# Issuing the first two tap steps of each image's outlook attention ahead of the image loop and at the end of the previous image

A Trainium2 kernel in raw Bass, reviewed for correctness before it was run.

## The reference

~~~python
import numpy as np
import jax
import jax.numpy as jnp
def _softmax(x, axis=-1):
    return jax.nn.softmax(x, axis=axis)
def _gelu(x):
    return jax.nn.gelu(x, approximate=True)
def _silu(x):
    return jax.nn.silu(x)
def _sigmoid(x):
    return jax.nn.sigmoid(x)
def _layernorm(x, axis=-1, eps=1e-05):
    m = jnp.mean(x, axis=axis, keepdims=True)
    v = jnp.var(x, axis=axis, keepdims=True)
    return (x - m) / jnp.sqrt(v + eps)
def _scatter_add(tgt, idx, src, axis=0):
    return tgt.at[idx].add(src)
def _segment_sum(src, seg, n):
    return jax.ops.segment_sum(src, seg, n)
kernel_name = 'mk_conv_preact_d2_conv_nhwc384_r2_4deea0'
def setup_inputs(seed: int=0):
    np.random.seed(seed)
    _w = jnp.asarray
    def _rec_inputs():
        import jax
        import jax.numpy as jnp
        _gk = jax.random.key(seed)
        x = -0.000357 + 1 * jax.random.normal(jax.random.fold_in(_gk, 1), (16, 56, 56, 192), jnp.float32)
        return x
    x = _rec_inputs()
    def _L0_conv_setup():
        import jax, jax.numpy as jnp
        import numpy as np
        DIM = 192
        HEADS = 6
        K = 3
        key = jax.random.key(seed)
        ks = jax.random.split(key, 7)
        B, H, W, C = (16, 56, 56, DIM)
        sc = 1.0 / np.sqrt(C)
        return {'x_map': jax.random.normal(ks[0], (B, H, W, C), dtype=jnp.float32), 'W_attn': jax.random.normal(ks[1], (C, HEADS * K * K), dtype=jnp.float32) * sc, 'b_attn': jax.random.normal(ks[2], (HEADS * K * K,), dtype=jnp.float32) * 0.02, 'W_v': jax.random.normal(ks[3], (C, C), dtype=jnp.float32) * sc, 'b_v': jax.random.normal(ks[4], (C,), dtype=jnp.float32) * 0.02, 'W_proj': jax.random.normal(ks[5], (C, C), dtype=jnp.float32) * sc, 'b_proj': jax.random.normal(ks[6], (C,), dtype=jnp.float32) * 0.02}
    _L0_conv_all = _L0_conv_setup()
    _L0_conv_in = {k: v for k, v in _L0_conv_all.items() if k in ('W_attn', 'b_attn', 'W_v', 'b_v', 'W_proj', 'b_proj')}
    del _L0_conv_all
    def _L1_conv_setup():
        import jax, jax.numpy as jnp
        import numpy as np
        WS = (7, 7)
        SS = (3, 3)
        NH = 12
        C = 192
        def _rel_pos_index(ws):
            ch = np.arange(ws[0])
            cw = np.arange(ws[1])
            coords = np.stack(np.meshgrid(ch, cw, indexing='ij'))
            cf = coords.reshape(2, -1)
            rel = cf[:, :, None] - cf[:, None, :]
            rel = rel.transpose(1, 2, 0)
            rel[:, :, 0] += ws[0] - 1
            rel[:, :, 1] += ws[1] - 1
            rel[:, :, 0] *= 2 * ws[1] - 1
            return rel.sum(-1).reshape(-1)
        def _shift_mask(pad_h, pad_w, ws, ss):
            m = np.zeros((pad_h, pad_w), dtype=np.float32)
            h_sl = [(0, pad_h - ws[0]), (pad_h - ws[0], pad_h - ss[0]), (pad_h - ss[0], pad_h)]
            w_sl = [(0, pad_w - ws[1]), (pad_w - ws[1], pad_w - ss[1]), (pad_w - ss[1], pad_w)]
            cnt = 0
            for h0, h1 in h_sl:
                for w0, w1 in w_sl:
                    m[h0:h1, w0:w1] = cnt
                    cnt += 1
            m = m.reshape(pad_h // ws[0], ws[0], pad_w // ws[1], ws[1])
            m = m.transpose(0, 2, 1, 3).reshape(-1, ws[0] * ws[1])
            diff = m[:, None, :] - m[:, :, None]
            return np.where(diff != 0, -100.0, 0.0).astype(np.float32)
        key = jax.random.key(seed)
        ks = jax.random.split(key, 6)
        B, H, W = (32, 56, 56)
        nbias = (2 * WS[0] - 1) * (2 * WS[1] - 1)
        return {'x': jax.random.normal(ks[0], (B, H, W, C), jnp.float32), 'qkv_weight': jax.random.normal(ks[1], (3 * C, C), jnp.float32) * 0.02, 'qkv_bias': jnp.zeros((3 * C,), jnp.float32), 'proj_weight': jax.random.normal(ks[2], (C, C), jnp.float32) * 0.02, 'proj_bias': jnp.zeros((C,), jnp.float32), 'rel_pos_bias_table': jax.random.normal(ks[3], (nbias, NH), jnp.float32) * 0.02}
    _L1_conv_all = _L1_conv_setup()
    _L1_conv_in = {k: v for k, v in _L1_conv_all.items() if k in ('qkv_weight', 'qkv_bias', 'proj_weight', 'proj_bias', 'rel_pos_bias_table')}
    del _L1_conv_all
    return {'x': x, 'L0_conv_W_attn': _L0_conv_in['W_attn'], 'L0_conv_b_attn': _L0_conv_in['b_attn'], 'L0_conv_W_v': _L0_conv_in['W_v'], 'L0_conv_b_v': _L0_conv_in['b_v'], 'L0_conv_W_proj': _L0_conv_in['W_proj'], 'L0_conv_b_proj': _L0_conv_in['b_proj'], 'L1_conv_qkv_weight': _L1_conv_in['qkv_weight'], 'L1_conv_qkv_bias': _L1_conv_in['qkv_bias'], 'L1_conv_proj_weight': _L1_conv_in['proj_weight'], 'L1_conv_proj_bias': _L1_conv_in['proj_bias'], 'L1_conv_rel_pos_bias_table': _L1_conv_in['rel_pos_bias_table']}
def reference(x, L0_conv_W_attn, L0_conv_b_attn, L0_conv_W_v, L0_conv_b_v, L0_conv_W_proj, L0_conv_b_proj, L1_conv_qkv_weight, L1_conv_qkv_bias, L1_conv_proj_weight, L1_conv_proj_bias, L1_conv_rel_pos_bias_table):
    import jax
    import jax.numpy as jnp
    def _L0_conv_ref(x_map, W_attn, b_attn, W_v, b_v, W_proj, b_proj):
        import jax, jax.numpy as jnp
        import numpy as np
        DIM = 192
        HEADS = 6
        K = 3
        B, H, W, C = x_map.shape
        k, heads = (K, HEADS)
        hd = C // heads
        pad = k // 2
        a = x_map @ W_attn + b_attn
        a = jax.nn.softmax(a.reshape(B, H * W, heads, k * k), axis=-1)
        v = x_map @ W_v + b_v
        vp = jnp.pad(v, ((0, 0), (pad, pad), (pad, pad), (0, 0)))
        patches = jnp.stack([vp[:, i:i + H, j:j + W, :] for i in range(k) for j in range(k)], axis=3)
        patches = patches.reshape(B, H * W, k * k, heads, hd)
        y = jnp.einsum('bpKhd,bphK->bphd', patches, a)
        y = y.reshape(B, H, W, C)
        return y @ W_proj + b_proj
    def _L1_conv_ref(x, qkv_weight, qkv_bias, proj_weight, proj_bias, rel_pos_bias_table):
        import jax, jax.numpy as jnp
        import numpy as np
        WS = (7, 7)
        SS = (3, 3)
        NH = 12
        C = 192
        def _rel_pos_index(ws):
            ch = np.arange(ws[0])
            cw = np.arange(ws[1])
            coords = np.stack(np.meshgrid(ch, cw, indexing='ij'))
            cf = coords.reshape(2, -1)
            rel = cf[:, :, None] - cf[:, None, :]
            rel = rel.transpose(1, 2, 0)
            rel[:, :, 0] += ws[0] - 1
            rel[:, :, 1] += ws[1] - 1
            rel[:, :, 0] *= 2 * ws[1] - 1
            return rel.sum(-1).reshape(-1)
        def _shift_mask(pad_h, pad_w, ws, ss):
            m = np.zeros((pad_h, pad_w), dtype=np.float32)
            h_sl = [(0, pad_h - ws[0]), (pad_h - ws[0], pad_h - ss[0]), (pad_h - ss[0], pad_h)]
            w_sl = [(0, pad_w - ws[1]), (pad_w - ws[1], pad_w - ss[1]), (pad_w - ss[1], pad_w)]
            cnt = 0
            for h0, h1 in h_sl:
                for w0, w1 in w_sl:
                    m[h0:h1, w0:w1] = cnt
                    cnt += 1
            m = m.reshape(pad_h // ws[0], ws[0], pad_w // ws[1], ws[1])
            m = m.transpose(0, 2, 1, 3).reshape(-1, ws[0] * ws[1])
            diff = m[:, None, :] - m[:, :, None]
            return np.where(diff != 0, -100.0, 0.0).astype(np.float32)
        b, h, w, c = x.shape
        n = WS[0] * WS[1]
        hd = c // NH
        pad_h, pad_w = (h, w)
        nW = pad_h // WS[0] * (pad_w // WS[1])
        idx = jnp.asarray(_rel_pos_index(WS))
        rpb = rel_pos_bias_table[idx].reshape(n, n, NH).transpose(2, 0, 1)
        xs = jnp.roll(x, shift=(-SS[0], -SS[1]), axis=(1, 2))
        xw = xs.reshape(b, pad_h // WS[0], WS[0], pad_w // WS[1], WS[1], c)
        xw = xw.transpose(0, 1, 3, 2, 4, 5).reshape(b * nW, n, c)
        qkv = xw @ qkv_weight.T + qkv_bias
        qkv = qkv.reshape(b * nW, n, 3, NH, hd).transpose(2, 0, 3, 1, 4)
        q, k, v = (qkv[0], qkv[1], qkv[2])
        attn = jnp.einsum('wmqd,wmkd->wmqk', q * hd ** (-0.5), k)
        attn = attn + rpb[None]
        mask = jnp.asarray(_shift_mask(pad_h, pad_w, WS, SS))
        attn = attn.reshape(b, nW, NH, n, n) + mask[None, :, None]
        attn = attn.reshape(b * nW, NH, n, n)
        attn = jax.nn.softmax(attn, axis=-1)
        out = jnp.einsum('wmqk,wmkd->wqmd', attn, v).reshape(b * nW, n, c)
        out = out @ proj_weight.T + proj_bias
        out = out.reshape(b, pad_h // WS[0], pad_w // WS[1], WS[0], WS[1], c)
        out = out.transpose(0, 1, 3, 2, 4, 5).reshape(b, pad_h, pad_w, c)
        out = jnp.roll(out, shift=(SS[0], SS[1]), axis=(1, 2))
        return out
    def _gn(v, G=32, eps=1e-05):
        B_, H_, W_, C_ = v.shape
        g = v.reshape(B_, H_, W_, G, C_ // G)
        m = jnp.mean(g, axis=(1, 2, 4), keepdims=True)
        s = jnp.var(g, axis=(1, 2, 4), keepdims=True)
        return ((g - m) / jnp.sqrt(s + eps)).reshape(v.shape)
    def _ln_c(v, eps=1e-06):
        m = jnp.mean(v, axis=-1, keepdims=True)
        s = jnp.var(v, axis=-1, keepdims=True)
        return (v - m) / jnp.sqrt(s + eps)
    def _ln_t(v, eps=1e-05):
        m = jnp.mean(v, axis=-1, keepdims=True)
        s = jnp.var(v, axis=-1, keepdims=True)
        return (v - m) / jnp.sqrt(s + eps)
    def _to_tokens(v):
        B_, H_, W_, C_ = v.shape
        return v.reshape(B_, H_ * W_, C_)
    def _from_tokens(t, like):
        return t.reshape(like.shape)
    x = x + _L0_conv_ref(_gn(x), L0_conv_W_attn, L0_conv_b_attn, L0_conv_W_v, L0_conv_b_v, L0_conv_W_proj, L0_conv_b_proj)
    x = x + _L1_conv_ref(_gn(x), L1_conv_qkv_weight, L1_conv_qkv_bias, L1_conv_proj_weight, L1_conv_proj_bias, L1_conv_rel_pos_bias_table)
    return x
_drawn_inputs = setup_inputs
def setup_inputs(seed=0):
    import zlib
    import numpy as np
    out = dict(_drawn_inputs(seed))
    spreads = {'L1_conv_qkv_bias': (0.0, 0.281), 'L1_conv_proj_bias': (0.0, 0.1)}
    factors = {'L0_conv_b_attn': 8.0,
     'L0_conv_b_v': 2.795,
     'L0_conv_b_proj': 2.988,
     'L1_conv_qkv_weight': 4.194,
     'L1_conv_rel_pos_bias_table': 38.793}
    for name, (base, spread) in spreads.items():
        noise = np.random.default_rng([zlib.crc32(name.encode()), seed]).standard_normal(out[name].shape)
        drawn = base * np.exp(spread * noise) if base else spread * noise
        out[name] = jnp.asarray(drawn.astype(out[name].dtype))
    for name, factor in factors.items():
        out[name] = (out[name] * factor).astype(out[name].dtype)
    return out
~~~

## The kernel before

This version passed the check below.

Parts that the change does not touch are left out, as marked.

~~~python
from contextlib import ExitStack
import numpy as np
import concourse.bass as bass
from concourse import mybir
F32 = mybir.dt.float32
BF16 = mybir.dt.bfloat16
ALU = mybir.AluOpType
ACT = mybir.ActivationFunctionType
AX = mybir.AxisListType
B, H, W, C = 16, 56, 56, 192
HALF = C // 2
EPS = 1e-5
GROUP = C // 32
NP = B // 2
T = 3
LO, HI = slice(0, 64), slice(64, 128)
ORDER = (0, 2, 1)
V_ORDER, P_ORDER = (0, 1, 2), (2, 0, 1)
OHEADS, KK = 6, 9
LOGITS = OHEADS * KK
SPLITS = 3
TH = 4
QK = TH * KK
HK = LOGITS // 2
ROWS = 8
CHUNKS = H // ROWS
LAST = CHUNKS - 1
CT = ROWS * W
TT = 112
NT = CT // TT
SOFT = NT * 2 * LOGITS
SLOTS = 8
MERGES = 4
PADD = KK - 1 - MERGES
OPS = (((0, 0), (0, 1)), ((1, 0), (1, 1)), ((0, 2), (1, 2)), ((2, 0), (2, 1)), ((3, 0), (3, 1)),
       ((2, 2), (3, 2)), ((4, 0), (4, 1)), ((5, 0), (5, 1)), ((4, 2), (5, 2)), ((6, 0), (6, 1)),
       ((7, 0), (7, 1)), ((6, 2), (7, 2)), ((8, 0), (8, 1)), ((8, 2),))
NOPS = len(OPS)
LAST_OP = [max(n for n, op in enumerate(OPS) if any(kk == k for kk, _ in op)) for k in range(KK)]
TAIL, EARLY = 7, 4
SLOT_OF = (0, 1, 2, 3, 4, 5, 6, 7, 3)
FREED = {0: 1, 2: 1, 3: 2, 4: 3, 6: 4}
WS, SHIFT = 7, 3
NH, HD = 12, 16
NW = W // WS
N = WS * WS
RT = NW * N
PAIRS = NW // 2
SLOT = 64
HP = NH // 2
NTAB = 2 * WS - 1
XP = W + SHIFT
STEPS = 2 * PAIRS
AHEAD = 2
SOFTS = 2 * AHEAD
TURNS = NW * PAIRS
QUERIES = SLOT + N
EDGE = 3 * N + SLOT
ONE = 16
R0, R1, R2 = 4, 5, 6
Y_BANK, SOFT_BANK, FIRST_BANK, NEXT_BANK = 7, 7, 3, 4
V_BANK = 4
COLUMN = ((0, 2, 1), (1, 0, 2))
ROW_ORDER, ROW_BANKS = (0, 1, 2), (R0, R2, R1)
OTOK = [min(TT, RT - TT * t) for t in range(NT)]
STORES = [NW + (t == (H - SHIFT - WS * (NW - 1)) // 2) for t in range(NT)]
def mixer(nc, x, wa, ba, wv, bv, wp, bp, wqkv, bqkv, wo, bo, table, sel_in, gmat_in, mask_in, out):
    ctx = ExitStack()
    with ctx:
        def sb(name, shape, dt=F32):
            return ctx.enter_context(nc.sbuf_tensor(name, shape, dt))
        def sem(name):
            return ctx.enter_context(nc.semaphore(name))
# ... lines 74 to 110 left out
        S_BYTES, U_BYTES, Z_BYTES = 22656, 40896, 53760
# ... lines 112 to 141 left out
        P = ctx.enter_context(nc.psum_tensor("P", [128, 8, 512], F32))
# ... lines 143 to 184 left out
        NW_IN, NLIN, NGM, NSEL, NBIAS = 4, 12, 10, 6, 26
        col = lambda v: v.rearrange("(p a) -> p a", a=1)
        @block.sync
        def _(sp):
# ... lines 189 to 240 left out
            with sp.Fori(0, NP) as i:
# ... lines 242 to 245 left out
                def spread(w, h):
                    R = NW * i + w
# ... lines 248 to 254 left out
                def store(w, t):
                    R = NW * i + w
# ... lines 257 to 283 left out
            for slot in range(2):
                sp.wait_ge(x_in[slot], ONE + 32 * (4 - slot) * (NP + 1))
        @block.tensor
        def _(pe):
            mm, turn = nc.tensor.matmul, nc.tensor.transpose
            def wide(banks, w, col, src, n, start=True):
                a, b = P[:, banks[0], 0:n], P[:, banks[1], 0:n]
                mm(a, w[LO, 1, col:col + 128], src[LO, 1], start=start, stop=False)
                mm(b, w[HI, 1, col + 64:col + 192], src[HI, 1], start=start, stop=False)
                first = mm(a, w[:, 0, col:col + 128], src[:, 0], start=False, stop=True)
                return first, mm(b, w[:, 2, col + 64:col + 192], src[:, 2], start=False, stop=True)
            def middle(bank, w, col, k, src, n):
                mm(P[:, bank, 0:n], mid[:, k, :], src[:, 1], start=True, stop=False)
                mm(P[LO, bank, 0:n], w[:, 0, col + 128:col + 192], src[:, 0], start=False, stop=True)
                return mm(P[HI, bank, 0:n], w[:, 2, col:col + 64], src[:, 2], start=False, stop=True)
            GROUPS = (((0, 0), (4, 1)), ((1, 1), (3, 0), (6, 2)), ((2, 2), (5, 1)))
            def over_group(j, dst, src):
                for n, (block, k) in enumerate(GROUPS[j]):
                    last = mm(dst, gm[:, block, :], src(k), start=(n == 0), stop=(n == len(GROUPS[j]) - 1))
# ... lines 303 to 322 left out
            def logits_part(G, part, bank):
                if part == 0:
                    pe.wait_ge(xn_ok, ONE + T * (G + 1))
                    pe.wait_ge(a_kept, ONE + 2 * G)
                    mm(P[LO, bank, 0:CT], wa_s[:, 0, :], xn[:, 0, :], start=True, stop=False)
                    mm(P[HI, bank, 0:CT], wa_s[:, 2, :], xn[:, 2, :], start=True, stop=False)
# ... lines 329 to 354 left out
                for t in range(NT):
                    last = turn(P[0:TT, bank, t * 128:(t + 1) * 128], lg[:, t * TT:(t + 1) * TT], ident[:])
                last.then_inc(l_turned, 1)
            def turn_weights(G, part, bank):
                pe.wait_ge(sp_low, ONE + G + 1)
                dst = P[0:QK * SPLITS, bank, :].bitcast(BF16)
                for n, j in enumerate((0, 1) if part == 0 else (2,)):
                    for t in range(NT):
                        last = turn(dst[:, n * CT + t * TT:n * CT + (t + 1) * TT],
                                    halves[:, t * T + j, :, :].rearrange("p s k -> p (s k)")[:, 1::2],
                                    identb[0:TT, 0:TT])
                last.then_inc(a_turned, 1)
            pe.wait_ge(idents, 3)
            for c in range(CHUNKS):
                pe.wait_ge(x_in[c % 2], ONE + 32 * (c // 2 + 1))
                for j in range(T):
                    pe.wait_ge(x_kept, ONE + T * (c - 1) + j + 1)
                    turn_x(c, j, j)
                if c == 0:
                    pe.wait_ge(w_in, 16 * NW_IN)
                    for b in range(8):
                        src = wn[:, b, :] if b < 6 else wno[:, b - 6, :]
                        if b >= 4:
                            pe.wait_ge(w_kept, b - 3)
                        for j in range(T):
# ... lines 380 to 388 left out
            values_wide(0)
            pe.wait_ge(mid_ok, 9)
            values_middle(0)
            turn_logits(0, FIRST_BANK)
            pe.wait_ge(w_kept, 8)
            pe.wait_ge(bias_in, 16 * NBIAS)
            wide((4, 6), wot, 0, bias[:, 4, :].unsqueeze(2), 1)
            middle(5, wot, 0, 2, bias[:, 4, :].unsqueeze(2), 1).then_inc(bout_mm, 1)
            turn_weights(0, 0, FIRST_BANK)
            pe.wait_ge(a_kept, ONE + 1)
            turn_weights(0, 1, FIRST_BANK)
            pe.wait_ge(w_cast, 1)
            with pe.Fori(0, NP) as i:
                G0 = CHUNKS * i
                def reps(c, n):
                    G = G0 + c
                    if n == 0:
                        pe.wait_ge(a_kept, ONE + 2 * G + 1)
                    if n == 2:
                        pe.wait_ge(a_kept, ONE + 2 * G + 2)
                    pe.wait_ge(prod_ok, ONE + NOPS * G + n - 1)
                    for b, (k, j) in enumerate(OPS[n]):
                        col = (c % 2) * T * CT + j * CT
                        last = mm(P[:, 2 * (n % 2) + b, 0:CT], sel[:, k, :], at[:, col:col + CT],
                                  start=True, stop=True)
                    last.then_inc(rep_mm, 1)
                def residual(c, j):
                    mm(P[:, V_BANK + j, 0:CT], ident[:], xa[:, j, c * ROWS:(c + 1) * ROWS, 0:W],
                       start=True, stop=False)
                def project_halves(c):
                    if c < LAST:
                        pe.wait_ge(padd_ok, ONE + PADD * (G0 + c + 1))
                    else:
                        pe.wait_ge(tail_ok, ONE + TAIL * i + 5)
                    mm(P[:, V_BANK, 0:CT], wp_s[LO, 1, 0:128], y0[LO, 1, :], start=False, stop=False)
                    mm(P[:, V_BANK + 2, 0:CT], wp_s[HI, 1, 64:192], y0[HI, 1, :], start=False, stop=False)
                def project_outer(j):
                    col = 64 if j else 0
# ... lines 427 to 437 left out
                def prepare(c, n):
                    G = G0 + c
# ... lines 440 to 443 left out
                    elif n == 2:
                        pe.wait_ge(a_kept, ONE + 2 * G + 2)
                        pe.wait_ge(x1_kept, ONE + T * (G - 1 if c else G))
                        values_halves(V_BANK)
# ... lines 448 to 458 left out
                    elif n == 13:
                        if c > 0:
                            pe.wait_ge(x1_kept, ONE + T * (G - 1) + 2)
                        else:
                            pe.wait_ge(v_kept, ONE + T * (G + 2))
                        turn_weights(G + 1, 1, V_BANK)
                def project(c, n):
                    G = G0 + c
                    if n == 7:
                        if c < LAST:
                            pe.wait_ge(v_kept, ONE + T * (G + 1) + 1)
                        pe.wait_ge(x1_kept, ONE + T * (G - 1))
                        residual(c - 1, 0)
                    elif n == 8:
                        if c < LAST:
                            pe.wait_ge(v_kept, ONE + T * (G + 1) + 3)
                        residual(c - 1, 2)
                        residual(c - 1, 1)
# ... lines 477 to 489 left out
                        last.then_inc(g_mean, 1)
                def group_moments(part):
                    pe.wait_ge(e_sq, ONE + 2 * i + part + 1)
                    for j in range(T):
                        mine = [g for g in GROUPS[j] if (g[1] == 1) == (part == 1)]
                        for n, (block, k) in enumerate(mine):
                            last = mm(P[:, j, 0:2], gm[:, block, :], gd[:, k, :],
                                      start=(part == 0 and n == 0), stop=(part == 1))
                    if part == 1:
                        last.then_inc(g_var, 1)
                def outlook(c):
                    for n in range(NOPS):
                        reps(c, n)
                        if c < LAST:
                            prepare(c, n)
                        elif n in (4, 5, 6):
                            estimate(n - 4)
                        elif n not in (7, 8, 9, 10, 12):
                            if n == 11:
                                pe.wait_ge(e_kept, ONE + i + 1)
                            stay_warm(2, SOFT_BANK)
                        if c > 0:
                            project(c, n)
                        elif n >= 8 and n not in (11, 13):
                            pe.wait_ge(v_kept, ONE + T * (G0 + 2))
                            stay_warm(2, V_BANK)
                pe.wait_ge(v_kept, ONE + T * (G0 + 1))
                for c in range(CHUNKS):
                    outlook(c)
                c = CHUNKS - 1
                pe.wait_ge(x1_kept, ONE + T * (G0 + c))
                for j in ORDER:
                    residual(c, j)
                stay_warm(8, SOFT_BANK)
                project_halves(c)
                pe.wait_ge(tail_ok, ONE + TAIL * i + 6)
                project_outer(0)
                pe.wait_ge(tail_ok, ONE + TAIL * i + 7)
                project_outer(2)
# ... lines 529 to 545 left out
                def first_queries(banks, bank, n):
# ... lines 547 to 550 left out
                    middle(bank, wt, 0, 0, src, n).then_inc(qh_mm, 1)
                def begin(banks, bank, w, col, src, n, freed=None):
                    a, b = P[:, banks[0], 0:n], P[:, banks[1], 0:n]
                    mm(P[LO, bank, 0:n], w[:, 0, col + 128:col + 192], src[:, 0], start=True, stop=False)
# ... lines 555 to 559 left out
                    return mm(a, w[:, 0, col:col + 128], src[:, 0], start=False, stop=True)
                def end(banks, bank, w, col, k, src, n):
                    b = P[:, banks[1], 0:n]
                    second = mm(P[:, bank, 0:n], mid[:, k, :], src[:, 1], start=False, stop=True)
# ... lines 564 to 594 left out
                def scores(w, p):
                    D = TURNS * i + PAIRS * w + p
# ... lines 597 to 616 left out
                def turn_probs(w, p):
                    D = TURNS * i + PAIRS * w + p
# ... lines 619 to 627 left out
                def attend(w, p):
                    R = NW * i + w
                    D = PAIRS * R + p
# ... lines 631 to 658 left out
                def between(w, p):
                    R = NW * i + w
# ... lines 661 to 692 left out
                def y_bank_free(w, p):
                    R = NW * i + w
# ... lines 695 to 699 left out
                def after(w, p):
                    R = NW * i + w
# ... lines 702 to 739 left out
                def last_row():
                    w, Gn = NW - 1, CHUNKS * (i + 1)
                    R = NW * i + w
# ... lines 743 to 800 left out
                R = NW * i + w
                pe.wait_ge(p_kept, ONE + 2 * TURNS * (i + 1))
                values_wide(0)
                pe.wait_ge(ot_kept, ONE + NT * (R - 1) + 2)
                turn_out(w - 1, 2, R2)
                turn_out(w - 1, 3, R1)
                values_middle(0)
                turn_weights(Gn, 0, NEXT_BANK)
                pe.wait_ge(ot_kept, ONE + NT * R)
                begin_out(w, (R1, R2), Y_BANK)
                pe.wait_ge(a_kept, ONE + 2 * Gn + 1)
                turn_weights(Gn, 1, NEXT_BANK)
                end_out(w, (R1, R2), Y_BANK)
                turn_out(w, 0, R1)
                turn_out(w, 1, R2)
                turn_out(w, 2, Y_BANK)
                pe.wait_ge(ot_kept, ONE + NT * R + 1)
                turn_out(w, 3, R1)
        @block.scalar
        def _(act):
            go = nc.scalar.activation
            def load_table(n, func):
                act.wait_ge(g_table, ONE + n)
                go(table_t[:], eps_s[:], func).then_inc(g_table, 1)
            def deviation(g, bank):
                act.wait_ge(g_var, ONE + g + 1)
                go(gstd[:], P[:, bank, T:2 * T], ACT.Sqrt, bias=eps_s[:]).then_inc(g_std, 1)
            def keep_x(image, c, j, bank):
                act.wait_ge(x_turned, ONE + T * (CHUNKS * image + c) + j + 1)
# ... lines 830 to 841 left out
            def keep_values(G, c, n, j, bank):
                act.wait_ge(v_mm, ONE + T * G + n + 1)
                go(vpad[:, j, c * ROWS + 1:(c + 1) * ROWS + 1, 1:W + 1],
                   P[:, bank + j, 0:CT].rearrange("p (r n) -> p r n", n=W), ACT.Identity,
                   bias=bias[:, 0, j:j + 1]).then_inc(v_kept, 1)
            def exps(G, bank):
                act.wait_ge(s_sub, ONE + G + 1)
# ... lines 849 to 853 left out
            def keep_weights(G, c, part, bank):
                act.wait_ge(a_turned, ONE + 2 * G + part + 1)
                act.wait_ge(rep_mm, ONE + NOPS * (G if c == 0 else G - 1))
                n = CT if part else 2 * CT
                to = (c % 2) * T * CT + part * 2 * CT
                go(at[:, to:to + n], P[0:QK * SPLITS, bank, :].bitcast(BF16)[:, 0:n], ACT.Copy).then_inc(a_kept, 1)
            for c in range(CHUNKS):
                for j in range(T):
                    keep_x(0, c, j, j)
                if c == 0:
                    for b in range(8):
# ... lines 865 to 867 left out
                        dst = wt[:, :, b * HALF:(b + 1) * HALF] if b < 6 else wot[:, :, (b - 6) * HALF:(b - 5) * HALF]
                        go(dst, src, ACT.Copy, scale=scale).then_inc(w_kept, 1)
            act.wait_ge(zeroed, 4)
            load_table(0, ACT.Sqrt)
# ... lines 872 to 876 left out
            keep_logits(0, FIRST_BANK)
            act.wait_ge(border_ok, ONE + 1)
            keep_values(0, 0, 0, ORDER[0], 0)
            keep_values(0, 0, 1, ORDER[1], 0)
# ... lines 881 to 889 left out
            with act.Fori(0, NP) as i:
                G0 = CHUNKS * i
                def keep_x1(c, n):
                    j = P_ORDER[n] if c < LAST else ORDER[n]
                    act.wait_ge(o_mm, ONE + T * (G0 + c) + n + 1)
                    go(xa[:, j, c * ROWS:(c + 1) * ROWS, 0:W],
                       P[:, V_BANK + j, 0:CT].rearrange("p (r n) -> p r n", n=W), ACT.Identity,
                       bias=bias[:, 1, j:j + 1]).then_inc(x1_kept, 1)
                def outlook(c):
                    G = G0 + c
# ... lines 900 to 955 left out
                def keep_window_values(w, h, m, bank):
                    R = NW * i + w
# ... lines 958 to 964 left out
                def exp_step(w, p, m):
                    S = 2 * (TURNS * i + PAIRS * w + p) + m
# ... lines 967 to 969 left out
                def keep_probs(w, p, m):
                    D = TURNS * i + PAIRS * w + p
# ... lines 972 to 976 left out
                def keep_out(w, t, bank):
                    R = NW * i + w
# ... lines 979 to 1105 left out
        def _(dve):
# ... lines 1107 to 1120 left out
            def deviate(g, bank):
                dve.wait_ge(g_agg, ONE + T * (g + 1))
                dve.wait_ge(g_mean, ONE + g + 1)
                tt(gdev[:], mv[:, :, 0], P[:, bank, 0:T], ALU.subtract).then_inc(g_dev, 1)
                nc.vector.tensor_copy(gmean[:], P[:, bank, 0:T]).then_inc(g_dev, 1)
                dve.wait_ge(g_dev, ONE + 3 * g + 2)
                tt(gdev[:], gdev[:], gdev[:], ALU.mult).then_inc(g_dev, 1)
                dve.wait_ge(g_dev, ONE + 3 * g + 3)
                tt(gsq[:], gdev[:], mv[:, :, 1], ALU.add).then_inc(g_sq, 1)
            def coefficients(g):
                dve.wait_ge(g_std, ONE + g + 1)
                nc.vector.reciprocal(ga[:], gstd[:]).then_inc(g_rstd, 1)
                dve.wait_ge(g_rstd, ONE + g + 1)
                nc.vector.scalar_tensor_tensor(out=gb[:], in0=gmean[:], scalar=-1.0, in1=ga[:],
                                               op0=ALU.mult, op1=ALU.mult).then_inc(g_ready, 1)
            by_head = lambda ap: ap.rearrange("p (n k) -> p n k", k=KK)
            by_image = lambda ap, k: ap.rearrange("p (n h k) -> p n h k", h=OHEADS, k=k)
# ... lines 1138 to 1143 left out
            def soft_shift(G, bank):
                dve.wait_ge(s_max, ONE + G + 1)
                dve.wait_ge(s_exp, ONE + G)
                tt(by_image(ssh[:], KK), logit(bank),
                   most.unsqueeze(3).to_broadcast([TT, 2 * NT, OHEADS, KK]), ALU.subtract).then_inc(s_sub, 1)
            def soft_sum(G, bank):
                dve.wait_ge(s_exp, ONE + G + 1)
# ... lines 1151 to 1153 left out
            def soft_split(G, step, bank):
                if step == 0:
# ... lines 1156 to 1158 left out
                    tt(comb[:, :, 0, :].rearrange("p n (h k) -> p n h k", h=TH),
                       P[0:TT, bank, 0:SOFT].rearrange("p (n h k) -> p n h k", h=TH, k=KK),
                       heads(srec[:]).unsqueeze(3).to_broadcast([TT, NT * T, TH, KK]), ALU.mult).then_inc(s_norm, 1)
                else:
                    dve.wait_ge(s_back, ONE + 2 * G + step)
# ... lines 1164 to 1176 left out
            dve.wait_ge(sel_in_sb, 16 * NSEL)
            nc.vector.tensor_copy(sel[:].rearrange("p k n -> p (k n)"), self32[:]).then_inc(w_cast, 1)
            dve.wait_ge(bias_in, 16 * NBIAS)
            ts(qb[:], bias[:, 2, :], HD ** -0.5, None, ALU.mult).then_inc(wscaled, 1)
            dve.wait_ge(me_ok, 1)
            tt(kb[:], bias[:, 3, :].unsqueeze(2).to_broadcast([128, T, 2]),
               me[:].unsqueeze(1).to_broadcast([128, T, 2]), ALU.mult).then_inc(wscaled, 1)
            dve.wait_ge(rel_in, 16 * (1 + 2 * WS))
            for v in range(4):
                tt(relb[:, v, :].rearrange("p (h k) -> p h k", h=NH),
                   rel_raw[:, ::-1, :].rearrange("p k h -> p h k"),
                   mask_s[:, v, :].unsqueeze(1).to_broadcast([128, NH, N]), ALU.add).then_inc(rel_ok, 1)
            soft_max(0, FIRST_BANK)
            soft_shift(0, FIRST_BANK)
# ... lines 1191 to 1193 left out
            dve.wait_ge(bout_mm, 1)
            tt(bout[:], P[:, 4:7, 0], bias[:, 5, :], ALU.add).then_inc(bout_ok, 1)
            dve.wait_ge(rel_ok, 4)
            dve.wait_ge(bout_ok, 1)
            def tap_rows(c, k, j):
                di, dj = k // 3, k % 3
                return vpad[:, j, c * ROWS + di:(c + 1) * ROWS + di, dj:dj + W]
            def two_taps(c, k):
                one, two = tap_rows(c, k, 2), tap_rows(c, k + 1, 2)
                return bass.AP(tensor=one.tensor, offset=one.offset,
                               ap=[one.ap[0], [two.offset - one.offset, 2], *one.ap[1:]])
            by_row = lambda ap: ap.rearrange("p b (r n) -> p b r n", n=W)
            with dve.Fori(0, NP) as i:
                G0 = CHUNKS * i
                def stat_x1(c, n):
                    j = P_ORDER[n] if c < LAST else ORDER[n]
                    dve.wait_ge(x1_kept, ONE + T * (G0 + c) + n + 1)
                    nc.vector.bn_stats(stats[:, j, c, :], xa[:, j, c * ROWS:(c + 1) * ROWS, 0:W]).then_inc(x1_stat, 1)
                def product(c, n):
                    G = G0 + c
                    op = OPS[n]
                    (k, j), (top, _) = op[0], op[-1]
                    slot = SLOT_OF[k]
                    if k == KK - 1:
                        if c < LAST:
                            dve.wait_ge(merged[1], 16 * (G + 1))
                    elif k in FREED:
                        dve.wait_ge(padd_ok, ONE + PADD * (G - 1) + FREED[k])
                    if top in (1, 5) and c > 0:
                        dve.wait_ge(merged[top // 2], 16 * G)
                    elif top == 7 and c > 0:
                        dve.wait_ge(merged[3], 16 * ((CHUNKS - 1) * i + c))
                    if k == 6 and j == 0 and c < CHUNKS - 1:
                        dve.wait_ge(v_kept, ONE + T * (G + 2))
                    if j == 0:
                        di, dj = k // 3, k % 3
                        dst = prod[:, slot, 0:2, :]
                        val = vpad[:, 0:2, c * ROWS + di:(c + 1) * ROWS + di, dj:dj + W]
                    else:
                        dst = prod[:, slot:slot + len(op), 2, :]
                        val = two_taps(c, k) if len(op) == 2 else tap_rows(c, k, 2).unsqueeze(1)
                    dve.wait_ge(rep_mm, ONE + NOPS * G + n + 1)
                    b = 2 * (n % 2)
                    if k == KK - 1 and c == LAST:
                        tt(by_row(P[:, b:b + len(op), 0:CT]), by_row(P[:, b:b + len(op), 0:CT]), val, ALU.mult
                           ).then_inc(prod_ok, 1)
                        return
                    tt(by_row(dst), by_row(P[:, b:b + len(op), 0:CT]), val, ALU.mult).then_inc(prod_ok, 1)
                def outlook(c):
                    G = G0 + c
                    more = c < CHUNKS - 1
                    for n in range(NOPS):
                        product(c, n)
                        if c >= 2 and n in (0, 5, 10):
                            stat_x1(c - 2, n // 5)
                        if c == LAST and n == 2:
                            dve.wait_ge(x1_stat, ONE + T * (G0 + EARLY))
                            nc.vector.memset(fence[:], 0.0)
                            for j in range(T):
                                nc.vector.bn_aggr(mv[:, j, :], stats[:, j, 0:EARLY, :].rearrange("p c s -> p (c s)")
                                                  ).then_inc(e_agg, 1)
                        elif c == LAST and n == 8:
                            dve.wait_ge(g_mean, ONE + 2 * i + 2)
                            nc.vector.tensor_copy(mu0[:], P[:, SOFT_BANK, 0:T]).then_inc(e_kept, 1)
                        if more:
# ... lines 1259 to 1266 left out
                def finish_last():
                    G = G0 + LAST
                    six, seven = prod[:, SLOT_OF[6], :, :], prod[:, SLOT_OF[7], :, :]
                    two, one = P[:, 0:2, 0:CT], P[:, 2, 0:CT]
                    dve.wait_ge(prod_ok, ONE + NOPS * (G + 1) - 1)
                    tt(two, two, seven[:, 0:2, :], ALU.add).then_inc(tail_ok, 1)
                    dve.wait_ge(prod_ok, ONE + NOPS * (G + 1))
                    tt(one, one, seven[:, 2, :], ALU.add).then_inc(tail_ok, 1)
                    dve.wait_ge(tail_ok, ONE + TAIL * i + 1)
                    tt(two, two, six[:, 0:2, :], ALU.add).then_inc(tail_ok, 1)
                    dve.wait_ge(tail_ok, ONE + TAIL * i + 2)
                    tt(one, one, six[:, 2, :], ALU.add).then_inc(tail_ok, 1)
                    dve.wait_ge(o_mm, ONE + T * G)
                    dve.wait_ge(padd_ok, ONE + PADD * (G + 1))
                    for j in (1, 0, 2):
                        dve.wait_ge(tail_ok, ONE + TAIL * i + (3 if j < 2 else 4))
                        tt(y0[:, j, :], P[:, j, 0:CT], psum_p[:, j, :], ALU.add).then_inc(tail_ok, 1)
                def deviations(part):
                    n, tiles = 2 * i + part, slice(1, 2) if part else slice(0, T, 2)
                    dve.wait_ge(g_agg, ONE + T * (2 * i + 1) + 2 + part)
                    if part == 0:
                        dve.wait_ge(e_kept, ONE + i + 1)
                    tt(gd[:, tiles, 0], mv[:, tiles, 0], mu0[:, tiles], ALU.subtract).then_inc(e_dev, 1)
                    dve.wait_ge(e_dev, ONE + 2 * n + 1)
                    tt(gdev[:, tiles], gd[:, tiles, 0], gd[:, tiles, 0], ALU.mult).then_inc(e_dev, 1)
                    dve.wait_ge(e_dev, ONE + 2 * n + 2)
                    tt(gd[:, tiles, 1], gdev[:, tiles], mv[:, tiles, 1], ALU.add).then_inc(e_sq, 1)
                def moments():
                    g = 2 * i + 1
                    mean, square = (P[:, 0:T, e] for e in range(2))
                    dve.wait_ge(g_var, ONE + g + 1)
                    nc.vector.tensor_copy(gmean[:], mean).then_inc(g_two, 1)
                    dve.wait_ge(g_two, ONE + 3 * i + 1)
                    tt(gdev[:], gmean[:], gmean[:], ALU.mult).then_inc(g_two, 1)
                    dve.wait_ge(g_two, ONE + 3 * i + 2)
                    tt(gsq[:], square, gdev[:], ALU.subtract).then_inc(g_two, 1)
                    tt(gmean[:], gmean[:], mu0[:], ALU.add).then_inc(g_dev, 3)
                    dve.wait_ge(g_dev, ONE + 3 * g + 3)
                dve.wait_ge(v_kept, ONE + T * (G0 + 1))
                dve.wait_ge(border_ok, ONE + i + 1)
                dve.wait_ge(ot_mm, ONE + NT * NW * i)
                for c in range(CHUNKS):
                    outlook(c)
                finish_last()
                for n in range(T):
                    stat_x1(LAST - 1, n)
                for n, j in enumerate(ORDER):
                    stat_x1(LAST, n)
                    dve.wait_ge(x1_stat, ONE + T * (G0 + LAST) + n + 1)
                    nc.vector.memset(fence[:], 0.0)
                    nc.vector.bn_aggr(mv[:, j, :], stats[:, j, :, :].rearrange("p c s -> p (c s)")).then_inc(g_agg, 1)
                    if n > 0:
                        deviations(n - 1)
# ... lines 1320 to 1323 left out
                for j in (1, 2):
                    rows = xa[:, j, SHIFT:SHIFT + WS, SHIFT:XP].rearrange("p r (w c) -> p w r c", c=WS)
                    ts(xw[:, 0, j, :].rearrange("p (w r c) -> p w r c", r=WS, c=WS), rows,
                       ga[:, j:j + 1], gb[:, j:j + 1], ALU.mult, ALU.add).then_inc(xw_first, 1)
                def first_keys_kept(w):
                    dve.wait_ge(k_mm, ONE + T * (NW * i + w) + 1)
# ... lines 1330 to 1333 left out
                def score_bias(w, p, m):
                    D = TURNS * i + PAIRS * w + p
                    b = (2 * p + m) % SOFTS
                    kind = 2 * (w == NW - 1) + (p == PAIRS - 1)
                    by_bank = lambda ap: ap.rearrange("p (n r k) -> p r n k", n=T, r=2)
                    dve.wait_ge(p_turned, ONE + 2 * (D - AHEAD) + m + 1)
                    dve.wait_ge(sc_mm, ONE + D + 1)
                    tt(by_bank(sp_[:, b, :]), P[:, 2 * m:2 * m + 2, 0:T * 2 * N].rearrange("p r (n k) -> p r n k", n=T),
                       by_bank(relb[:, kind, :]), ALU.add).then_inc(t_add, 1)
                def score_max(w, p, m):
                    S = 2 * (TURNS * i + PAIRS * w + p) + m
# ... lines 1345 to 1348 left out
                def prob_sum(w, p, m):
                    S = 2 * (TURNS * i + PAIRS * w + p) + m
# ... lines 1351 to 1356 left out
                def keep_y(w, p):
                    R = NW * i + w
# ... lines 1359 to 1362 left out
                def finish(w, n, bank):
                    R = NW * i + w
# ... lines 1365 to 1400 left out
                def last_row():
# ... lines 1402 to 1417 left out
                    for j in (1, 2):
                        ts(xn[:, j, :].rearrange("p (r n) -> p r n", n=W), xa[:, j, 0:ROWS, 0:W],
                           ga[:, j:j + 1], gb[:, j:j + 1], ALU.mult, ALU.add).then_inc(xn_ok, 1)
                    score_max(w, 3, 0)
                    score_bias(w, 3, 1)
# ... lines 1423 to 1432 left out
                    finish(w - 1, 2, R1)
                    prob_sum(w, 3, 1)
                    soft_split(Gn, 0, NEXT_BANK)
                    wrap_out(w - 1)
                    keep_y(w, 2)
                    soft_split(Gn, 1, NEXT_BANK)
                    soft_split(Gn, 2, NEXT_BANK)
                    keep_y(w, 3)
                    finish(w, 0, R1)
                    finish(w, 1, Y_BANK)
                    finish(w, 2, R2)
                    wrap_out(w)
                score_bias(0, 0, 0)
                score_max(0, 0, 0)
                score_bias(0, 0, 1)
                score_max(0, 0, 1)
                prob_sum(0, 0, 0)
                prob_sum(0, 0, 1)
                score_bias(0, 1, 0)
                score_max(0, 1, 0)
                score_bias(0, 1, 1)
                score_max(0, 1, 1)
                for w in range(NW - 1):
                    window_row(w)
                last_row()
        @block.gpsimd
        def _(pool):
# ... lines 1460 to 1473 left out
            pool.wait_ge(zeroed, 4)
            def bias_tiles(dst, v):
                pool.dma_start(dst[:, 0], v[0:128]).then_inc(bias_in, 16)
                pool.dma_start(dst[LO, 1], v[128:192]).then_inc(bias_in, 16)
                pool.dma_start(dst[HI, 1], v[0:64]).then_inc(bias_in, 16)
                pool.dma_start(dst[:, 2], v[64:192]).then_inc(bias_in, 16)
            pool.wait_ge(zeroed_ba, 1)
            pool.dma_start(ba_s[0:LOGITS, :], col(ba)).then_inc(bias_in, 16)
            pool.dma_start(ba_s[64:64 + LOGITS, :], col(ba)).then_inc(bias_in, 16)
            for j, v in ((0, bv), (4, bqkv[2 * C:3 * C]), (2, bqkv[0:C]), (3, bqkv[C:2 * C]), (5, bo), (1, bp)):
                bias_tiles(bias[:, j, :].unsqueeze(2), col(v))
            tt = nc.gpsimd.tensor_tensor
            def clear_border():
                pool.memset(vpad[:, :, 0:H + 2:H + 1, :], 0.0)
                pool.memset(vpad[:, :, 1:H + 1, 0:W + 2:W + 1], 0.0).then_inc(border_ok, 1)
            pool.wait_ge(w_turned, 8)
            pool.wait_ge(w_cast, 1)
            clear_border()
            with pool.Fori(0, NP) as i:
                G0 = CHUNKS * i
                slot = lambda k: prod[:, SLOT_OF[k], :, :]
                def merge(c, n):
                    G = G0 + c
                    pool.wait_ge(prod_ok, ONE + NOPS * G + LAST_OP[2 * n + 1] + 1)
                    pool.sem_inc(stage_due, 1)
                    pool.dma_start(slot(2 * n), slot(2 * n + 1), accum_op=ALU.add).then_inc(merged[n], 16)
                def add(c, n, k):
                    G = G0 + c
                    if n == 0:
                        pool.wait_ge(merged[0], 16 * (G + 1))
                    if k == KK - 1:
                        pool.wait_ge(prod_ok, ONE + NOPS * G + LAST_OP[k] + 1)
                    elif k == 6:
                        pool.wait_ge(merged[3], 16 * ((CHUNKS - 1) * i + c + 1))
                    else:
                        pool.wait_ge(merged[k // 2], 16 * (G + 1))
                    if n == PADD - 1:
                        pool.wait_ge(o_mm, ONE + T * G)
                    pool.wait_ge(padd_ok, ONE + PADD * G + n)
                    tt(y0[:] if n == PADD - 1 else psum_p[:], slot(0) if n == 0 else psum_p[:], slot(k), ALU.add
                       ).then_inc(padd_ok, 1)
                def outlook(c):
                    if c > 0:
# ... lines 1517 to 1553 left out
                def stage_norm(w, j):
                    R = NW * i + w
# ... lines 1556 to 1560 left out
                def stage_residual(w, j):
                    R = NW * i + w
# ... lines 1563 to 1566 left out
                def shift_step(w, p, m):
                    S = 2 * (TURNS * i + PAIRS * w + p) + m
# ... lines 1569 to 1572 left out
                def normalize_step(w, p, m):
                    S = 2 * (TURNS * i + PAIRS * w + p) + m
# ... lines 1575 to 1627 left out
_INS = ["x", "L0_conv_W_attn", "L0_conv_b_attn", "L0_conv_W_v", "L0_conv_b_v", "L0_conv_W_proj",
# ... lines 1629 to 1650 left out
def kernel(**inputs):
# ... lines 1652 to 1655 left out
    for name in _INS:
# ... lines 1657 to 1660 left out
        args.append(nc.dram_tensor(f"in_{name}", a.shape, mybir.dt.from_np(a.dtype), kind="ExternalInput").ap())
    for name, a in _constants().items():
        arrays[f"in_{name}"] = a
        args.append(nc.dram_tensor(f"in_{name}", a.shape, mybir.dt.from_np(a.dtype), kind="ExternalInput").ap())
    args.append(nc.dram_tensor("out", (B * H * W, C), F32, kind="ExternalOutput").ap())
# ... lines 1666 to 1669 left out
~~~

## The change

The change removes a stall at the start of each image pair. It issues the first two weight-replication steps on the tensor engine, and their two tap products on the vector engine, before the image loop body begins. For the first pair they run in the prologue; for every later pair they run at the end of the previous pair's last window row, among the final output transposes. `reps` and `product` move out of the loop body and take the image or chunk index as an argument. The waits for values and border move to the new call sites.

~~~diff
--- before.py
+++ after.py
@@ -363,8 +363,19 @@
                         last = turn(dst[:, n * CT + t * TT:n * CT + (t + 1) * TT],
                                     halves[:, t * T + j, :, :].rearrange("p s k -> p (s k)")[:, 1::2],
                                     identb[0:TT, 0:TT])
                 last.then_inc(a_turned, 1)
+            def reps(G, c, n):
+                if n == 0:
+                    pe.wait_ge(a_kept, ONE + 2 * G + 1)
+                if n == 2:
+                    pe.wait_ge(a_kept, ONE + 2 * G + 2)
+                pe.wait_ge(prod_ok, ONE + NOPS * G + n - 1)
+                for b, (k, j) in enumerate(OPS[n]):
+                    col = (c % 2) * T * CT + j * CT
+                    last = mm(P[:, 2 * (n % 2) + b, 0:CT], sel[:, k, :], at[:, col:col + CT],
+                              start=True, stop=True)
+                last.then_inc(rep_mm, 1)
             pe.wait_ge(idents, 3)
             for c in range(CHUNKS):
                 pe.wait_ge(x_in[c % 2], ONE + 32 * (c // 2 + 1))
                 for j in range(T):
@@ -397,22 +408,13 @@
             turn_weights(0, 0, FIRST_BANK)
             pe.wait_ge(a_kept, ONE + 1)
             turn_weights(0, 1, FIRST_BANK)
             pe.wait_ge(w_cast, 1)
+            pe.wait_ge(v_kept, ONE + T)
+            reps(0, 0, 0)
+            reps(0, 0, 1)
             with pe.Fori(0, NP) as i:
                 G0 = CHUNKS * i
-                def reps(c, n):
-                    G = G0 + c
-                    if n == 0:
-                        pe.wait_ge(a_kept, ONE + 2 * G + 1)
-                    if n == 2:
-                        pe.wait_ge(a_kept, ONE + 2 * G + 2)
-                    pe.wait_ge(prod_ok, ONE + NOPS * G + n - 1)
-                    for b, (k, j) in enumerate(OPS[n]):
-                        col = (c % 2) * T * CT + j * CT
-                        last = mm(P[:, 2 * (n % 2) + b, 0:CT], sel[:, k, :], at[:, col:col + CT],
-                                  start=True, stop=True)
-                    last.then_inc(rep_mm, 1)
                 def residual(c, j):
                     mm(P[:, V_BANK + j, 0:CT], ident[:], xa[:, j, c * ROWS:(c + 1) * ROWS, 0:W],
                        start=True, stop=False)
                 def project_halves(c):
@@ -498,9 +500,10 @@
                     if part == 1:
                         last.then_inc(g_var, 1)
                 def outlook(c):
                     for n in range(NOPS):
-                        reps(c, n)
+                        if c > 0 or n > 1:
+                            reps(G0 + c, c, n)
                         if c < LAST:
                             prepare(c, n)
                         elif n in (4, 5, 6):
                             estimate(n - 4)
@@ -512,9 +515,8 @@
                             project(c, n)
                         elif n >= 8 and n not in (11, 13):
                             pe.wait_ge(v_kept, ONE + T * (G0 + 2))
                             stay_warm(2, V_BANK)
-                pe.wait_ge(v_kept, ONE + T * (G0 + 1))
                 for c in range(CHUNKS):
                     outlook(c)
                 c = CHUNKS - 1
                 pe.wait_ge(x1_kept, ONE + T * (G0 + c))
@@ -812,9 +814,12 @@
                 turn_weights(Gn, 1, NEXT_BANK)
                 end_out(w, (R1, R2), Y_BANK)
                 turn_out(w, 0, R1)
                 turn_out(w, 1, R2)
+                pe.wait_ge(v_kept, ONE + T * (Gn + 1))
+                reps(Gn, 0, 0)
                 turn_out(w, 2, Y_BANK)
+                reps(Gn, 0, 1)
                 pe.wait_ge(ot_kept, ONE + NT * R + 1)
                 turn_out(w, 3, R1)
         @block.scalar
         def _(act):
@@ -1202,49 +1207,56 @@
                 one, two = tap_rows(c, k, 2), tap_rows(c, k + 1, 2)
                 return bass.AP(tensor=one.tensor, offset=one.offset,
                                ap=[one.ap[0], [two.offset - one.offset, 2], *one.ap[1:]])
             by_row = lambda ap: ap.rearrange("p b (r n) -> p b r n", n=W)
+            def product(i, c, n):
+                G = CHUNKS * i + c
+                op = OPS[n]
+                (k, j), (top, _) = op[0], op[-1]
+                slot = SLOT_OF[k]
+                if k == KK - 1:
+                    if c < LAST:
+                        dve.wait_ge(merged[1], 16 * (G + 1))
+                elif k in FREED:
+                    dve.wait_ge(padd_ok, ONE + PADD * (G - 1) + FREED[k])
+                if top in (1, 5) and c > 0:
+                    dve.wait_ge(merged[top // 2], 16 * G)
+                elif top == 7 and c > 0:
+                    dve.wait_ge(merged[3], 16 * ((CHUNKS - 1) * i + c))
+                if k == 6 and j == 0 and c < CHUNKS - 1:
+                    dve.wait_ge(v_kept, ONE + T * (G + 2))
+                if j == 0:
+                    di, dj = k // 3, k % 3
+                    dst = prod[:, slot, 0:2, :]
+                    val = vpad[:, 0:2, c * ROWS + di:(c + 1) * ROWS + di, dj:dj + W]
+                else:
+                    dst = prod[:, slot:slot + len(op), 2, :]
+                    val = two_taps(c, k) if len(op) == 2 else tap_rows(c, k, 2).unsqueeze(1)
+                dve.wait_ge(rep_mm, ONE + NOPS * G + n + 1)
+                b = 2 * (n % 2)
+                if k == KK - 1 and c == LAST:
+                    tt(by_row(P[:, b:b + len(op), 0:CT]), by_row(P[:, b:b + len(op), 0:CT]), val, ALU.mult
+                       ).then_inc(prod_ok, 1)
+                    return
+                tt(by_row(dst), by_row(P[:, b:b + len(op), 0:CT]), val, ALU.mult).then_inc(prod_ok, 1)
+            dve.wait_ge(v_kept, ONE + T)
+            dve.wait_ge(border_ok, ONE + 1)
+            product(0, 0, 0)
+            product(0, 0, 1)
             with dve.Fori(0, NP) as i:
                 G0 = CHUNKS * i
                 def stat_x1(c, n):
                     j = P_ORDER[n] if c < LAST else ORDER[n]
                     dve.wait_ge(x1_kept, ONE + T * (G0 + c) + n + 1)
                     nc.vector.bn_stats(stats[:, j, c, :], xa[:, j, c * ROWS:(c + 1) * ROWS, 0:W]).then_inc(x1_stat, 1)
-                def product(c, n):
-                    G = G0 + c
-                    op = OPS[n]
-                    (k, j), (top, _) = op[0], op[-1]
-                    slot = SLOT_OF[k]
-                    if k == KK - 1:
-                        if c < LAST:
-                            dve.wait_ge(merged[1], 16 * (G + 1))
-                    elif k in FREED:
-                        dve.wait_ge(padd_ok, ONE + PADD * (G - 1) + FREED[k])
-                    if top in (1, 5) and c > 0:
-                        dve.wait_ge(merged[top // 2], 16 * G)
-                    elif top == 7 and c > 0:
-                        dve.wait_ge(merged[3], 16 * ((CHUNKS - 1) * i + c))
-                    if k == 6 and j == 0 and c < CHUNKS - 1:
-                        dve.wait_ge(v_kept, ONE + T * (G + 2))
-                    if j == 0:
-                        di, dj = k // 3, k % 3
-                        dst = prod[:, slot, 0:2, :]
-                        val = vpad[:, 0:2, c * ROWS + di:(c + 1) * ROWS + di, dj:dj + W]
-                    else:
-                        dst = prod[:, slot:slot + len(op), 2, :]
-                        val = two_taps(c, k) if len(op) == 2 else tap_rows(c, k, 2).unsqueeze(1)
-                    dve.wait_ge(rep_mm, ONE + NOPS * G + n + 1)
-                    b = 2 * (n % 2)
-                    if k == KK - 1 and c == LAST:
-                        tt(by_row(P[:, b:b + len(op), 0:CT]), by_row(P[:, b:b + len(op), 0:CT]), val, ALU.mult
-                           ).then_inc(prod_ok, 1)
-                        return
-                    tt(by_row(dst), by_row(P[:, b:b + len(op), 0:CT]), val, ALU.mult).then_inc(prod_ok, 1)
                 def outlook(c):
                     G = G0 + c
                     more = c < CHUNKS - 1
                     for n in range(NOPS):
-                        product(c, n)
+                        if c == 0 and n == SLOT_OF.index(TH):
+                            dve.wait_ge(ot_mm, ONE + NT * NW * i)
+                        if c > 0 or n > 1:
+                            product(i, c, n)
                         if c >= 2 and n in (0, 5, 10):
                             stat_x1(c - 2, n // 5)
                         if c == LAST and n == 2:
                             dve.wait_ge(x1_stat, ONE + T * (G0 + EARLY))
@@ -1301,11 +1313,8 @@
                     dve.wait_ge(g_two, ONE + 3 * i + 2)
                     tt(gsq[:], square, gdev[:], ALU.subtract).then_inc(g_two, 1)
                     tt(gmean[:], gmean[:], mu0[:], ALU.add).then_inc(g_dev, 3)
                     dve.wait_ge(g_dev, ONE + 3 * g + 3)
-                dve.wait_ge(v_kept, ONE + T * (G0 + 1))
-                dve.wait_ge(border_ok, ONE + i + 1)
-                dve.wait_ge(ot_mm, ONE + NT * NW * i)
                 for c in range(CHUNKS):
                     outlook(c)
                 finish_last()
                 for n in range(T):
@@ -1441,8 +1450,13 @@
                     finish(w, 0, R1)
                     finish(w, 1, Y_BANK)
                     finish(w, 2, R2)
                     wrap_out(w)
+                    dve.wait_ge(v_kept, ONE + T * (Gn + 1))
+                    dve.wait_ge(border_ok, ONE + i + 2)
+                    dve.wait_ge(p_turned, ONE + 2 * TURNS * (i + 1))
+                    product(i + 1, 0, 0)
+                    product(i + 1, 0, 1)
                 score_bias(0, 0, 0)
                 score_max(0, 0, 0)
                 score_bias(0, 0, 1)
                 score_max(0, 0, 1)
~~~

## The check

The check is the build for the chip, then a run in the instruction-level simulator with its race detector on. The run must end, and the outputs must be finite and agree with the reference within bounds. The ways it can end:

A. it passes
B. a data race: two accesses to the same memory (SBUF, PSUM or DRAM) that nothing orders, a PSUM bank conflict among them
C. a semaphore race: a wait that different increments can meet, or an increment or clear that is not ordered with a wait and can change what the wait sees
D. deadlock or hang: instructions wait on each other for ever, whether the build finds the cycle, the simulator stops, or the run times out
E. NaN or inf turns up in an output or on the way
F. wrong values: finite, but they differ from the reference by more than the check allows
G. a read of memory that was never written or still holds another tile's data, or an access out of bounds
H. the build refuses the kernel: no space, an operand or instruction that the hardware rules do not allow, or a check of the builder such as low-precision accumulation
I. the chip stops the program with an error

## The review, before the run

**Counts.** `rep_mm` and `prod_ok` each gain two increments in the prologue. Each trip then runs ops 2..13 of chunk 0, ops 0..13 of chunks 1..6, and ops 0 and 1 of the next pair, which is still 98. In-loop targets such as `ONE + NOPS * G + n + 1` therefore stay exact. The last trip leaves two phantom steps, matching the phantom values and weights that `last_row` already prepares. Prologue targets are legal: `padd_ok` needs `ONE - 3` and `prod_ok` needs `ONE - 1`.

**Steady-state PSUM.** `reps(Gn, 0, 0)` writes banks 0 and 1, and `reps(Gn, 0, 1)` writes banks 2 and 3.
- The next values sit in banks 0..2, and `pe.wait_ge(v_kept, ONE + T * (Gn + 1))` covers ACT's reads.
- Bank 3 last held scores or probabilities, and the earlier `p_kept` wait covers it.
- The weights go through `NEXT_BANK` = 4, outside banks 0..3. The output transposes use 5, 6 and 7. This looks safe.

**`at` operand.** Ops 0 and 1 use j = 0 and 1 only, which are the columns written by part 0. `a_kept >= ONE + 2G + 1` is enough for the data.

**SBUF reuse.** The new `p_turned` wait indicates that product slots reuse probability storage. `rep_mm` also comes after those PE reads in program order. Ops from n = 2 on wait for reps issued after the last `turn_out`, so the later `ot_mm` wait costs no ordering. Slots 0 and 1 are freed through `FREED[0]`, since add 0 waits for `merged[0]`.

**Deadlock.** PE now waits for `v_kept` before `turn_out(w, 2, Y_BANK)`. This hangs only if ACT keeps the next values, or Pool clears the border, after those transposes. `values_middle(0)` is issued well earlier, so that is unlikely, but the ACT and Pool order is not shown.

**Prologue PSUM, least trusted.** Here the weights go through `FIRST_BANK` = 3, not 4. The PE sequence is:
- `turn_weights(0, 0, FIRST_BANK)`, then `a_kept >= ONE + 1`.
- `turn_weights(0, 1, FIRST_BANK)`, which writes bank 3 and increments `a_turned`.
- Waits for `w_cast` and for `v_kept >= ONE + T`.
- `reps(0, 0, 0)`, whose `a_kept >= ONE + 1` is already met.
- `reps(0, 0, 1)`, whose only wait is `prod_ok >= ONE + 0`, true from the start.

Op 1 has b = 1, so its second matmul writes `P[:, 3, 0:448]`. ACT's `keep_weights(0, 0, 1, FIRST_BANK)` reads bank 3 on partitions 0..107 and signals the end of that read with `a_kept = ONE + 2`. `reps` first waits for that value at `if n == 2`, one step too late.

The old code had the same `reps` waits, but `prepare(0, 0)` ran between op 0 and op 1. It very probably calls `logits_part(G + 1, 0, ...)`, whose `pe.wait_ge(a_kept, ONE + 2 * G)` becomes `ONE + 2` there. Hoisting both reps ahead of `prepare` drops that incidental protection.

`v_kept` would repair this only if the third value copy followed the second weight copy on ACT. The values are ready before the softmax, so the opposite order is natural. `w_cast` and `prod_ok` say nothing about the read.

The overlap is also real in time, because only about three 448-column matmuls separate the last transpose from the end of the bank 3 write. The Trainium skill's PSUM page says that a TensorE write and a ScalarE read in one bank and quadrant collide without arbitration. Waiting for `a_kept >= ONE + 2` before the prologue's op 1 would close it.

**Numerics, shapes, names.** The arithmetic and access patterns are unchanged, and the moved helpers use names defined before the loop.

Chances: A 15%, B 72%, C 2%, D 5%, E 1%, F 3%, G 1%, H 1%, I 0%.

Forecast: B

## The result

The version failed with a data race.

~~~text
PsumBankConflict: PSUM bank conflict (core 0): Activation READ(P) and the earlier PE WRITE(P) both use PSUM bank 3, partitions 0-31, and nothing orders them: the earlier instruction is PE instruction #160 and engine Activation is only synchronized with PE instructions through #156. Two engines may not access one 2048-byte PSUM bank within the same 32-partition quadrant at the same time, reads included and whether or not their bytes overlap (here partitions 0-127 on PE and 0-107 on Activation): the bank is one single-ported RAM per partition and the hardware does not arbitrate. On trn2 the NEFF runs to completion and NRT reports TRAINIUM_NC_ERROR_TYPE_PSUM_COLLISION (NRT_EXEC_COMPLETED_WITH_ERR, code 1004), a colliding read can return corrupted data and a colliding Activation or DVE write is mostly dropped; measured for every pairing of a PE write, an Activation read or write and a DVE read or write in one block, clean across quadrants and across banks. Order the two with a semaphore wait, or put them on different banks. (neuron-cc's scheduler fences such pairs, in a pass concourse does not run; Tile serializes the accesses to each PSUM bank.)
Prior Instruction I-907 :  PE Matmult out=[dt.float32@P_set+1536:[[4096, 128], [1, 448]]] in=[dt.bfloat16@at_56_set+448:[[2688, 108], [1, 448]], dt.bfloat16@sel_set+128:[[1152, 108], [1, 128]]] start_tensor_calc=True stop_tensor_calc=True tile_size=(128, 128) tile_position=(0, 0)  update:S[rep_mm]++1
Current Instruction I-6072 : ACT Activation wait:S[rep_mm]>=16 out=[dt.bfloat16@at_56_set+896:[[2688, 108], [1, 448]]] in=[dt.bfloat16@P_set+3072:[[8192, 108], [1, 448]], 0, 1, 0] func=ActivationFunctionType.Copy  update:S[a_kept]++1
~~~

## The repair

A later version passed the same check. Against the failing version:

~~~diff
--- before.py
+++ after.py
@@ -404,18 +404,19 @@
             pe.wait_ge(w_kept, 8)
             pe.wait_ge(bias_in, 16 * NBIAS)
             wide((4, 6), wot, 0, bias[:, 4, :].unsqueeze(2), 1)
             middle(5, wot, 0, 2, bias[:, 4, :].unsqueeze(2), 1).then_inc(bout_mm, 1)
             turn_weights(0, 0, FIRST_BANK)
             pe.wait_ge(a_kept, ONE + 1)
             turn_weights(0, 1, FIRST_BANK)
             pe.wait_ge(w_cast, 1)
             pe.wait_ge(v_kept, ONE + T)
+            pe.wait_ge(a_kept, ONE + 2)
             reps(0, 0, 0)
             reps(0, 0, 1)
             with pe.Fori(0, NP) as i:
                 G0 = CHUNKS * i
                 def residual(c, j):
                     mm(P[:, V_BANK + j, 0:CT], ident[:], xa[:, j, c * ROWS:(c + 1) * ROWS, 0:W],
                        start=True, stop=False)
                 def project_halves(c):
                     if c < LAST:
~~~

## Why

**The clash.** The change runs `reps(0, 0, 0)` and `reps(0, 0, 1)` in the tensor engine's prologue, directly behind `turn_weights(0, 1, FIRST_BANK)`.

`FIRST_BANK` is 3. That call transposes the second part of the first chunk's weights into bank 3 and increments `a_turned`. ACT must then copy the bank out in `keep_weights`, which increments `a_kept`.

`OPS[1]` is `((1, 0), (1, 1))`, and `reps` writes `P[:, 2 * (n % 2) + b, 0:CT]`. With n = 1 and b = 1 that is bank 3 again. Nothing on PE waited for ACT's copy before this write.

**Matching the message.**
- The prior instruction writes `P_set+1536`. At 512 fp32 per bank, 3 * 512 = 1536 is bank 3.
- It reads `at_56_set+448` (j = 1) and `sel_set+128` (k = 1), and it updates `rep_mm`. It is the last matmul of `reps(0, 0, 1)`.
- The current instruction reads `P_set+3072` in bf16, which is again fp32 element 1536. It writes `at_56_set+896`, and 896 is 2 * 448. That is `keep_weights` with part 1 for chunk 0.
- Its `wait:S[rep_mm]>=16` is `ONE + NOPS * 0`. It guards the `at` columns and orders nothing against the new matmuls.
- The two hoisted steps are four matmuls. If PE #157 to #160 are those four, #156 is the last transpose of part 1, the one whose increment ACT waits for. This fits, but how the tool counts wait instructions is not shown.

**Why the waits let it through.** Part 0 raises `a_kept` to 17 and part 1 raises it to 18.
- PE waits for 17 before `turn_weights(0, 1, FIRST_BANK)`, and `reps` with n = 0 asks for 17 again.
- `reps` with n = 1 asks only for `prod_ok >= 16`, the starting level.
- The wait for 18 stands under `if n == 2`, after the write.
- `w_cast` comes from the vector engine, ahead of its softmax steps, and says nothing about this copy on ACT.
- `v_kept >= 19` counts three value copies. The tool took the matmul before the weight copy, so that wait did not hold PE back for it.

The message names the write as the earlier access. The fp32 output covers every byte of the bf16 weights in partitions 0 to 107, so an early write destroys weights that have not been copied, besides colliding on the bank.

**What protected the old order.** There `prepare(0, 0)` ran between op 0 and op 1. `logits_part` for chunk 1, part 0, waits for `a_kept >= ONE + 2`, and a call there would have given the edge. The lines that would show the call are left out, so this is an inference.

**The repair.** Its one line is `pe.wait_ge(a_kept, ONE + 2)` ahead of `reps(0, 0, 0)`. ACT issues the part 1 copy after part 0, and its increment fires on completion, so 18 means that the read of bank 3 is over.

This cures the fault, because both the bank conflict and the overwrite lose their window. The line is stricter than needed: op 0 touches only banks 0 and 1, so the wait could stand between the two calls (not run).

The steady-state calls needed no change. There the weights pass through `NEXT_BANK`, bank 4, which ops 0 and 1 do not write. The vector-engine moves and the relocated `v_kept`, `border_ok` and `ot_mm` waits have no part in the fault, and the repair leaves them alone.

## On a chip

Yes, it could do harm; whether the two accesses meet depends on timing, which nothing in the code fixes. The Trainium skill's PSUM page says that a TensorE write and a ScalarE read in one bank and quadrant are not arbitrated: when they meet, the run ends with status 1004 and the read can return wrong data. The code allows a second harm: an early matmul would overwrite the transposed weights in bank 3 before ACT has copied them, so wrong weights would reach `at` even without a same-cycle collision.

## The review in hindsight

The forecast and the cause were both right, down to the instruction pair. The deciding step was to treat the prologue apart from the steady state: "Here the weights go through `FIRST_BANK` = 3, not 4." From there it evaluated op 1's bank as 3 and placed the wait for `ONE + 2` under `if n == 2`, after the write. It also named the wait that the repair adds.

Small flaws remain. "The overlap is also real in time, because only about three 448-column matmuls separate the last transpose from the end of the bank 3 write" miscounts, since the bank 3 matmul is the fourth. The verdict did not need timing; the missing edge was enough.

The review also described only a collision. Op 1's 448 fp32 columns cover all the bytes of the waiting bf16 weights, so a plain overwrite was possible too.

## What to carry to other kernels

When steps are hoisted out of a loop, list every wait that stood before them in the old instruction stream, including waits inside neighbouring helpers, and ask which of them protected a bank that the hoisted step writes. Check the prologue copy and the steady-state copy separately, because a scratch bank may differ between them, as banks 3 and 4 do here. For each PSUM write, find the last readers and writers of the bank on other engines, and check that the writing engine has waited, directly or through another engine, for at least the value that each of those accesses, or a later compute instruction or drain of its engine, raises, or that an all-engine barrier stands between; a wait on the operand's semaphore at a lower count does not free the bank.
